# A change to a kernel

A Trainium2 kernel in Tile for eight cores. Each change is traced through the code before it is run; then its result is given, and at the end why.

## The inputs

From the reference program:

~~~python
kernel_name = 'mk_adaln_d1_jaxref_r4_392f64'
~~~

The reference program's inputs, by name, type and shape, before any split over the cores:

~~~text
L0_attn_x: bfloat16 [8, 512, 256]
L0_attn_gamma_h: bfloat16 [256]
L0_attn_wq_h: bfloat16 [256, 512]
L0_attn_wkv_h: bfloat16 [256, 1024]
L0_attn_wo_h: bfloat16 [512, 256]
L0_attn_ln_g: bfloat16 [256]
L0_attn_ln_b: bfloat16 [256]
L0_attn_wqkv_l: bfloat16 [256, 1536]
L0_attn_wo_l: bfloat16 [512, 256]
L0_attn_rt_q: bfloat16 [256]
L0_attn_rt_kv: bfloat16 [256]
L0_ffn_W_fc: bfloat16 [1024, 256]
L0_ffn_W_proj: bfloat16 [256, 1024]
L0_c: bfloat16 [8, 256]
L0_wmod: bfloat16 [256, 1536]
~~~

## The kernel

This version passes the check below.

~~~python
import contextlib
import ml_dtypes
import numpy as np
import concourse.bass as bass
import concourse.tile as tile
from concourse import mybir
from concourse.replica_groups import get_cc_xor_peer_info
F32 = mybir.dt.float32
BF = mybir.dt.bfloat16
ACT = mybir.ActivationFunctionType
ALU = mybir.AluOpType
AX = mybir.AxisListType
NT, D, H, DH, INNER, NSEL, FF = 512, 256, 8, 64, 512, 256, 1024
NB = NT // 128
EPS = 1e-5
BETA, THRESHOLD, STEPS = 0.9, 1.0, 5
NEG = -1e30
TIE = -1e-37
def input_shard_spec():
    ax = ("core_a", "core_b", "hbm")
    return {"L0_attn_x": (ax, None, None), "L0_c": (ax, None), "L0_ffn_W_fc": (ax, None), "L0_ffn_W_proj": (None, ax)}
def _spike_count(y):
    mem, n = 0.0, 0
    for _ in range(STEPS):
        mem = BETA * mem + y - (1.0 if mem > THRESHOLD else 0.0) * THRESHOLD
        n += mem > THRESHOLD
    return n
def _spike_thresholds():
    out = []
    for k in range(1, STEPS + 1):
        lo, hi = 0.0, 2.0 * THRESHOLD
        for _ in range(100):
            mid = 0.5 * (lo + hi)
            lo, hi = (mid, hi) if _spike_count(mid) < k else (lo, mid)
        out.append(lo)
    return out
C_ID, C_IOTA, C_TIE, C_NM, C_SEL = 0, 128, 384, 1280, 1792
C_END = C_SEL + 5 * 128 + 4
def _constants():
    c = np.zeros((128, C_END), np.float32)
    p = np.arange(128)
    c[:, C_ID : C_ID + 128] = np.eye(128)
    c[:, C_IOTA : C_IOTA + 256] = np.arange(256)[None]
    c[:, C_TIE : C_TIE + 896] = np.where(np.arange(896)[None] > p[:, None] + 384, TIE, 0.0)
    nm = c[:, C_NM : C_NM + 512].reshape(128, 4, 2, 64)
    for b in range(NB):
        if b + 1 < NB:
            nm[64:, b, :, 4 + b + 1] = 1.0
        if b >= 1:
            nm[:64, b, :, 8 + b - 1] = 1.0
    mask = c[:, C_SEL : C_SEL + 640].reshape(2, 64, 5, 128)
    for j in range(4):
        mask[:, 4 + j, j, 64:] = NEG
        mask[:, 8 + j, j, :64] = NEG
    c[:, C_SEL + 640 :].reshape(2, 64, 4)[:, :4] = np.eye(4)
    return c.astype(ml_dtypes.bfloat16)
def kernel(tc, ins, outs):
    nc = tc.nc
    out = outs[0]
    g = {k.removeprefix("L0_").removeprefix("attn_"): v for k, v in ins.items()}
    const_d = nc.inline_tensor(_constants(), name="own_consts")
    pe, dve, act, pool = nc.tensor, nc.vector, nc.scalar, nc.gpsimd
    with tc.sbuf_pool(name="w", bufs=1) as W, tc.psum_pool(name="ps", bufs=8) as PS:
        def sb(shape, dt, name):
            return W.tile(shape, dt, name=name)
        def bank(dt=F32, shape=(128, 512)):
            return PS.tile(list(shape), dt, name="ps", tag="ps")
        load = nc.sync.dma_start
        cT = sb([128, 2], BF, "cT")
        x = sb([128, NB, D], BF, "x")
        wmod = sb([128, 2, 6 * D], BF, "wmod")
        params = sb([128, 3, 2], BF, "params")
        rtc = sb([128, 2, 2], BF, "rtc")
        cst = sb([128, C_END], BF, "cst")
        wsh = sb([128, 2, D], BF, "wsh")
        wqkv = sb([128, 2, 3 * INNER], BF, "wqkv")
        wkvh = sb([128, 2, 2 * INNER], BF, "wkvh")
        wqh = sb([128, 2, INNER], BF, "wqh")
        wol = sb([128, 4, D], BF, "wol")
        woh = sb([128, 4, D], BF, "woh")
        xv = g["x"][0].rearrange("(n p) d -> p n d", p=128)
        wmv = g["wmod"].rearrange("(k p) n -> p k n", p=128)
        wqv = g["wqkv_l"].rearrange("(k p) n -> p k n", p=128)
        with nc.allow_non_contiguous_dma("256 two-byte elements"):
            load(cT[:], g["c"][0].rearrange("(k p) -> p k", p=128))
        load(cst[:, 0:128], const_d[:, 0:128])
        for hf in range(2):
            act.dma_start(x[:, 2 * hf : 2 * hf + 2], xv[:, 2 * hf : 2 * hf + 2])
        act.preload_act_table_set("natural_log_exp_and_others")
        load(wmod[:, :, : 2 * D], wmv[:, :, : 2 * D])
        with nc.allow_non_contiguous_dma("512 two-byte elements"):
            for i, n in enumerate(("rt_q", "rt_kv")):
                load(rtc[:, i, :], g[n].rearrange("(k p) -> p k", p=128))
        load(wsh[:, 0, :], g["ffn_W_fc"][:, :])
        load(wsh[:, 1, :].rearrange("p (k f) -> p k f", k=2), g["ffn_W_proj"].rearrange("(k p) f -> p k f", p=128))
        with nc.allow_non_contiguous_dma("768 two-byte elements"):
            for i, n in enumerate(("gamma_h", "ln_g", "ln_b")):
                load(params[:, i, :], g[n].rearrange("(k p) -> p k", p=128))
        load(cst[:, 128:], const_d[:, 128:])
        load(wqkv[:, :, : 2 * INNER], wqv[:, :, : 2 * INNER])
        load(wkvh[:], g["wkv_h"].rearrange("(k p) n -> p k n", p=128))
        load(wqh[:], g["wq_h"].rearrange("(k p) n -> p k n", p=128))
        load(wmod[:, :, 2 * D :], wmv[:, :, 2 * D :])
        load(wqkv[:, :, 2 * INNER :], wqv[:, :, 2 * INNER :])
        load(wol[:], g["wo_l"].rearrange("(k p) n -> p k n", p=128))
        load(woh[:], g["wo_h"].rearrange("(k p) n -> p k n", p=128))
        idb = cst[:, C_ID : C_ID + 128]
        iota = cst[:, C_IOTA : C_IOTA + 256]
        nm = cst[:, C_NM : C_NM + 512].rearrange("p (b r c) -> p b r c", b=4, r=2)
        sel = sb([128, 4, 5, 128], BF, "sel")
        eps = sb([128, 1], F32, "eps")
        pool.memset(eps[:], EPS)
        zero = sb([128, 1], F32, "zero")
        pool.memset(zero[:], 0.0)
        ones = sb([128, 128], BF, "ones")
        pool.memset(ones[:], 1.0)
        def rsqrt(dst, src, bias, n):
            t = sb([128, n], F32, dst.tensor.name + "_ln")
            act.activation(t[:], src, ACT.Ln, bias=bias, scale=1.0)
            act.activation(dst, t[:], ACT.Exp, bias=zero[:], scale=-0.5)
        idf = sb([128, 128], F32, "idf")
        sg = sb([128, 2], F32, "sg")
        sgh = sb([128, 2], BF, "sgh")
        xT = sb([128, 2, NT], BF, "xT")
        st1 = sb([128, NB, 6], F32, "st1")
        mv1 = sb([128, NB, 2], F32, "mv1")
        r1 = sb([128, NB], F32, "r1")
        nv = sb([128, NB], F32, "nv")
        nu = sb([128, NB], F32, "nu")
        sca = sb([128, 2, D], F32, "sca")
        wf = sb([128, 2, 2], F32, "wf")
        wd = sb([128, 2, 2, 2], F32, "wd")
        wp = sb([128, 3, 2, 2], BF, "wp")
        wsum = sb([128, 2], F32, "wsum")
        wgT = sb([128, 8, 4, 128], BF, "wgT")
        wmy = sb([128, 4, 128], BF, "wmy")
        par = sb([128, 6], F32, "par")
        S = sb([128, 2, NB], F32, "S")
        h = sb([128, NB, D], F32, "h")
        t1 = sb([128, NB, D], F32, "t1")
        sq = sb([128, D], F32, "sq")
        hs = sb([128, NB], F32, "hs")
        hss = sb([128, NB], F32, "hss")
        ms = sb([128, 2, NB], F32, "ms")
        rr = sb([128, 2, NB], F32, "rr")
        nmr = sb([128, NB], F32, "nmr")
        xl = sb([128, NB, D], BF, "xl")
        hr = sb([128, NB, D], BF, "hr")
        xlT = sb([128, 2, NT], BF, "xlT")
        v = sb([128, NB, H, DH + 1], BF, "v")
        hv = sb([128, 2, H, DH + 1], BF, "hv")
        nmh = sb([128, 2, 2, 64], BF, "nmh")
        PT = [sb([128, 4, 2, 384], BF, f"PT{j}") for j in range(NB)]
        every = sb([128, 8, NB, D], BF, "every")
        SR = {}
        def transpose_x(hf):
            ps = bank(BF)
            for k in range(2):
                for i in range(2):
                    pe.transpose(ps[:, (2 * k + i) * 128 : (2 * k + i + 1) * 128], x[:, 2 * hf + i, k * 128 : (k + 1) * 128], idb)
            act.copy(xT[:, :, hf * 256 : (hf + 1) * 256], ps[:].rearrange("p (k n) -> p k n", k=2))
        def mod_row(n):
            m1 = bank(F32, (128, D))
            for k in range(2):
                pe.matmul(m1[:], sgh[:, k : k + 1].to_broadcast([128, 128]), wmod[:, k, n * D : (n + 1) * D], start=k == 0, stop=k == 1)
            act.activation(sca[:, n, :], m1[:], ACT.Copy, bias=float(n))
        def center(b):
            dve.scalar_tensor_tensor(t1[:, b, :], x[:, b, :], mv1[:, b, 0:1], sca[:, 1, :], ALU.subtract, ALU.mult)
        def make_h(b):
            dve.scalar_tensor_tensor(h[:, b, :], t1[:, b, :], r1[:, b : b + 1], sca[:, 0, :], ALU.mult, ALU.add, accum_out=hs[:, b : b + 1])
            act.activation(sq[:], h[:, b, :], ACT.Square, accum_out=hss[:, b : b + 1])
        def warm_pe(n):
            ps = bank()
            for _ in range(n):
                pe.matmul(ps[:], ones[:], wmod[:, 0, 0:512], start=True, stop=True)
        def head():
            pool.tensor_copy(idf[:], idb)
            act.activation(sg[:], cT[:], ACT.Exp, bias=zero[:], scale=-1.0)
            transpose_x(0)
            for b in range(2):
                dve.bn_stats(st1[:, b, :], x[:, b, :])
            dve.tensor_scalar(sg[:], sg[:], 1.0, None, ALU.add)
            dve.reciprocal(sg[:], sg[:])
            dve.tensor_tensor(sgh[:], sg[:], cT[:], ALU.mult)
            for b in range(2, 4):
                dve.bn_stats(st1[:, b, :], x[:, b, :])
            for b in range(4):
                dve.bn_aggr(mv1[:, b, :], st1[:, b, :])
            rsqrt(r1[:], mv1[:, :, 1], eps[:], NB)
            pca = bank(F32, (128, 2))
            for k in range(2):
                for kk in range(2):
                    pe.matmul(pca[:, k : k + 1], wmod[:, kk, D + k * 128 : D + (k + 1) * 128], sgh[:, kk : kk + 1], start=kk == 0, stop=kk == 1)
            for r in range(2):
                dve.scalar_tensor_tensor(wf[:, r, :], pca[:], 1.0, rtc[:, r, :], ALU.add, ALU.mult)
            mod_row(1)
            mod_row(0)
            transpose_x(1)
            pool.tensor_copy(wp[:, 0], wf[:])
            pool.tensor_tensor(wd[:, 0], wf[:], wp[:, 0], ALU.subtract)
            pool.tensor_copy(wp[:, 1], wd[:, 0])
            pool.tensor_tensor(wd[:, 1], wd[:, 0], wp[:, 1], ALU.subtract)
            pool.tensor_copy(wp[:, 2], wd[:, 1])
            dve.tensor_scalar(nv[:], mv1[:, :, 1], -0.5, -0.5 * EPS, ALU.mult, ALU.add)
            dve.tensor_tensor(nu[:], r1[:], r1[:], ALU.mult)
            center(0)
            dve.tensor_tensor(nu[:], nu[:], nv[:], ALU.mult)
            center(1)
            dve.scalar_tensor_tensor(r1[:], nu[:], 1.5, r1[:], ALU.add, ALU.mult)
            make_h(0)
            make_h(1)
            center(2)
            psc = bank(F32, (128, NB + 1, 2))
            for b in (0, 1, NB, 2, 3):
                for k in range(2):
                    for n in range(3):
                        pe.matmul(psc[:, b, :], ones[:] if b == NB else xT[:, k, b * 128 : (b + 1) * 128], wp[:, n, :, k], start=(k, n) == (0, 0), stop=(k, n) == (1, 2))
            warm_pe(6)
            dve.tensor_copy(wsum[:], psc[:, NB, :])
            make_h(2)
            dve.tensor_tensor(S[:], mv1[:, :, 0].unsqueeze(1).to_broadcast([128, 2, NB]), wsum[:].unsqueeze(2).to_broadcast([128, 2, NB]), ALU.mult)
            center(3)
            dve.tensor_tensor(S[:], psc[:, 0:NB, :].rearrange("p b r -> p r b"), S[:], ALU.subtract)
            make_h(3)
            dve.tensor_tensor(S[:], S[:], r1[:].unsqueeze(1).to_broadcast([128, 2, NB]), ALU.mult)
            for r in (1, 0):
                SR[r] = bank()
                for b in range(NB):
                    pe.transpose(SR[r][:, b * 128 : (b + 1) * 128], S[:, r, b : b + 1].to_broadcast([128, 128]), idf[:])
            ps = bank(BF)
            for i in range(4):
                pe.transpose(ps[:, i * 128 : (i + 1) * 128], wsh[:, i // 2, (i % 2) * 128 : (i % 2) * 128 + 128], idb)
            warm_pe(2)
            dve.tensor_tensor(ms[:, 0, :], hs[:], hs[:], ALU.mult)
            dve.scalar_tensor_tensor(ms[:, 0, :], hss[:], float(D), ms[:, 0, :], ALU.mult, ALU.subtract)
            dve.tensor_scalar(ms[:, 1, :], hss[:], float(D), 1e-24 * D, ALU.mult, ALU.max)
            dve.tensor_scalar(ms[:, 0, :], ms[:, 0, :], 0.0, EPS * D * D, ALU.max, ALU.add)
            act.activation(rr[:], ms[:], ACT.Ln, bias=zero[:], scale=1.0 / D**2)
            act.activation(rr[:], rr[:], ACT.Exp, bias=zero[:], scale=-0.5)
            dve.scalar_tensor_tensor(nmr[:], hs[:], -1.0 / D, rr[:, 0, :], ALU.mult, ALU.mult)
            for b in range(NB):
                if b % 2:
                    act.activation(xl[:, b, :], h[:, b, :], ACT.Identity, bias=nmr[:, b : b + 1], scale=rr[:, 0, b : b + 1])
                else:
                    dve.tensor_scalar(xl[:, b, :], h[:, b, :], rr[:, 0, b : b + 1], nmr[:, b : b + 1], ALU.mult, ALU.add)
            act.copy(wmy[:], ps[:].rearrange("p (i n) -> p i n", i=4))
            pool.tensor_copy(par[:], params[:].rearrange("p a k -> p (a k)"))
            for b in range(NB):
                pool.tensor_scalar(hr[:, b, :], h[:, b, :], rr[:, 1, b : b + 1], None, ALU.mult)
            ninc = cc.remote_dma_broadcast_einops(wgT[:].rearrange("p r i n -> p r (i n)"), wmy[:].rearrange("p i n -> p (i n)"), remote_sem=cc.sems[0], repeat="R p f -> S p R f")
            for k in range(2):
                ps = bank(BF)
                for b in range(NB):
                    pe.transpose(ps[:, b * 128 : (b + 1) * 128], xl[:, b, k * 128 : (k + 1) * 128], idb)
                act.activation(xlT[:, k, :], ps[:], ACT.Identity, bias=par[:, 4 + k : 5 + k], scale=par[:, 2 + k : 3 + k])
            mask = cst[:, C_SEL : C_SEL + 640]
            for i in range(4):
                pool.tensor_tensor(sel[:, i].rearrange("p j m -> p (j m)"), mask, cst[:, C_SEL + 640 + i : C_SEL + 641 + i].to_broadcast([128, 640]), ALU.add)
            pool.memset(v[:, :, :, DH : DH + 1], 1.0)
            pool.memset(hv[:, :, :, DH : DH + 1], 1.0)
            pool.memset(nmh[:], 0.0)
            for j in range(NB):
                lo, hi = (128 if j == 0 else 64), (256 if j == NB - 1 else 320)
                pool.memset(PT[j][:, :, :, 0:lo], 0.0)
                pool.memset(PT[j][:, :, :, hi:384], 0.0)
            cc.wait_inc(cc.sems[0], ninc, acquire=[wgT[:]])
            for r in range(1, 8):
                pool.memset(every[:, r].rearrange("p n d -> p (n d)").bitcast(mybir.dt.uint32), 0)
        everyone = (mybir.EngineType.PE, mybir.EngineType.DVE, mybir.EngineType.Activation, mybir.EngineType.Pool)
        with tc.collective(replica_groups=[list(range(8))], shared_outs=[wgT[:]], sems=1) as cc:
            with tc.manual_schedule(engines=set(everyone)):
                head()
        qT = sb([128, 4, NT], BF, "qT")
        kT = sb([128, 4, NT], BF, "kT")
        def light_qk(i):
            for dst, c0 in ((qT, 0), (kT, INNER)):
                ps = bank()
                for k in range(2):
                    pe.matmul(ps[:], wqkv[:, k, c0 + i * 128 : c0 + (i + 1) * 128], xlT[:, k, :], start=k == 0, stop=k == 1)
                act.copy(dst[:, i, :], ps[:])
        def light_v(b):
            ps = bank()
            for k in range(2):
                pe.matmul(ps[:], xlT[:, k, b * 128 : (b + 1) * 128], wqkv[:, k, 2 * INNER :], start=k == 0, stop=k == 1)
            act.copy(v[:, b, :, 0:DH], ps[:].rearrange("p (h d) -> p h d", h=H))
        P = {}
        junk = sb([128, NT], BF, "junk")
        def route(r):
            s, srow = S[:, r, :], SR[r]
            rank = sb([128, NB], F32, f"rank{r}")
            Pr = sb([128, NB, NSEL], BF, f"P{r}")
            for b in range(NB):
                u = C_TIE + 384 - 128 * b
                dve.scalar_tensor_tensor(junk[:], srow[:], s[:, b : b + 1], cst[:, u : u + NT], ALU.subtract, ALU.is_gt, accum_out=rank[:, b : b + 1])
                dve.tensor_scalar(Pr[:, b, :], iota, rank[:, b : b + 1], None, ALU.is_equal)
            P[r] = Pr
        rT = {}
        def gather(r):
            t = sb([128, 2, NSEL], BF, f"rT{r}")
            ps = bank()
            for k in range(2):
                for b in range(NB):
                    pe.matmul(ps[:, k * 256 : (k + 1) * 256], hr[:, b, k * 128 : (k + 1) * 128], P[r][:, b, :], start=b == 0, stop=b == NB - 1)
            for k in range(2):
                act.activation(t[:, k, :], ps[:, k * 256 : (k + 1) * 256], ACT.Copy, scale=par[:, k : k + 1])
            rT[r] = t
        PqT = sb([128, 2, NT], BF, "PqT")
        def scatter_matrix(*rbs):
            for rb in rbs:
                ps = bank(BF)
                for b in range(NB):
                    pe.transpose(ps[:, b * 128 : (b + 1) * 128], P[0][:, b, rb * 128 : (rb + 1) * 128], idb)
                dve.tensor_copy(PqT[:, rb, :], ps[:])
        hqT = sb([128, 4, NSEL], BF, "hqT")
        hkT = sb([128, 4, NSEL], BF, "hkT")
        def heavy_proj(dst, wt, r, parts=(0, 1)):
            for i in [2 * p for p in parts]:
                ps = bank()
                for ii in range(2):
                    c0 = (i + ii) * 128
                    for k in range(2):
                        pe.matmul(ps[:, ii * 256 : (ii + 1) * 256], wt[:, k, c0 : c0 + 128], rT[r][:, k, :], start=k == 0, stop=k == 1)
                act.copy(dst[:, i : i + 2, :], ps[:].rearrange("p (i n) -> p i n", i=2))
        def heavy_v(*bs):
            for b in bs:
                ps = bank()
                for k in range(2):
                    pe.matmul(ps[:], rT[1][:, k, b * 128 : (b + 1) * 128], wkvh[:, k, INNER:], start=k == 0, stop=k == 1)
                act.copy(hv[:, b, :, 0:DH], ps[:].rearrange("p (h d) -> p h d", h=H))
        col = sb([128, 8], F32, "col")
        gab = sb([128, 2, 2], F32, "gab")
        sgn = sb([128, 2, 2], F32, "sgn")
        ga = sb([128, D], F32, "ga")
        dgb = sb([128, 2, 128], BF, "dgb")
        def cond2():
            pcol = bank(F32, (128, 8))
            for n in range(8):
                c0 = 2 * D + n * 128
                for k in range(2):
                    pe.matmul(pcol[:, n : n + 1], wmod[:, k, c0 : c0 + 128], sgh[:, k : k + 1], start=k == 0, stop=k == 1)
            act.copy(col[:], pcol[:])
            dve.tensor_scalar(col[:, 4:6], col[:, 4:6], 1.0, None, ALU.add)
            for n, c0, mul in ((0, 0, 1.0), (1, 6, 1.0 / STEPS)):
                act.activation(gab[:, n, :], col[:, c0 : c0 + 2], ACT.Abs)
                dve.tensor_scalar(sgn[:, n, :], col[:, c0 : c0 + 2], 0.0, None, ALU.is_ge)
                dve.tensor_scalar(sgn[:, n, :], sgn[:, n, :], 2.0 * mul, -mul, ALU.mult, ALU.add)
                dve.scalar_tensor_tensor(gab[:, n, :], gab[:, n, :], 0.25, sgn[:, n, :], ALU.max, ALU.mult)
        def cond3():
            pga = bank(F32, (128, D))
            for k in range(2):
                pe.transpose(pga[:, k * 128 : (k + 1) * 128], gab[:, 0, k : k + 1].to_broadcast([128, 128]), idf[:])
            act.copy(ga[:], pga[:])
            for k in range(2):
                dve.tensor_scalar(dgb[:, k, :], idb, gab[:, 1, k : k + 1], None, ALU.mult)
            for w in (woh, wol):
                pool.tensor_tensor(w[:], w[:], ga[:].unsqueeze(1).to_broadcast([128, 4, D]), ALU.mult)
        hp = lambda r: slice(r * 64, r * 64 + 64)
        def st_pair():
            return [bank(F32, (128, 2, 256)) for _ in range(2)]
        def recip(o):
            rec = W.tile([128, 4], F32, name="rec", tag="rec", bufs=4)
            dve.reciprocal(rec[:], o[:, :, DH])
            return rec
        def finish(o, dst, rec=None):
            rec = rec or recip(o)
            dve.tensor_tensor(dst.rearrange("p (h d) -> p h d", h=4), o[:, :, 0:DH], rec[:].unsqueeze(2).to_broadcast([128, 4, DH]), ALU.mult)
        aug = sb([128, NT], BF, "aug")
        osb = sb([128, NB, INNER], BF, "osb")
        oT = sb([128, NB, 4, 128], BF, "oT")
        def light_max(j, gg):
            st = st_pair()
            for ii in range(2):
                i = gg * 2 + ii
                for w in (2 * j, 2 * j + 1):
                    k0, k1 = max(w - 1, 0), min(w + 2, 8)
                    n = (k1 - k0) * 64
                    for r in range(2):
                        o = st[r][(w % 2) * 64 : (w % 2) * 64 + 64, ii, :]
                        q = qT[hp(r), i, w * 64 : w * 64 + 64]
                        pe.matmul(o[:, 0:n], q, kT[hp(r), i, k0 * 64 : k1 * 64], start=True, stop=True)
                        if n < 192:
                            pe.matmul(o[:, n:192], q, kT[hp(r), i, w * 64 : w * 64 + 64], start=True, stop=True)
            for r in range(2):
                dve.tensor_reduce(nm[:, j, r, gg * 2 : gg * 2 + 2], st[r][:, :, 0:192], AX.X, ALU.max, negate=True)
        def light_aug(j):
            ps = bank(BF, (128, 128))
            pe.transpose(ps[:], nm[:, j].rearrange("p r c -> p (r c)"), idb)
            act.copy(aug[:, j * 128 : (j + 1) * 128], ps[:])
        def light_exp(j, gg):
            q0, q1 = max(128 * j - 64, 0), min(128 * j + 192, NT)
            o0 = 64 + q0 - (128 * j - 64)
            n = q1 - q0
            st = st_pair()
            for ii in range(2):
                i = gg * 2 + ii
                for r in range(2):
                    pe.matmul(st[r][:, ii, 0:n], kT[hp(r), i, j * 128 : (j + 1) * 128], qT[hp(r), i, q0:q1], start=True, stop=False)
                for r in range(2):
                    pe.matmul(st[r][:, ii, 0:n], sel[hp(r), i, j, :], aug[hp(r), q0:q1], start=False, stop=True)
            for r in range(2):
                act.activation(PT[j][:, gg * 2 : gg * 2 + 2, r, o0 : o0 + n], st[r][:, :, 0:n], ACT.Exp, bias=zero[:], scale=DH**-0.5)
        def light_out_mm(j, gg):
            o = bank(F32, (128, 4, DH + 1))
            for hh in range(4):
                hd = gg * 4 + hh
                src = [jj for jj in (j - 1, j, j + 1) if 0 <= jj < NB]
                for n, jj in enumerate(src):
                    c0 = 128 + (j - jj) * 128
                    pe.matmul(o[:, hh, :], PT[jj][:, hd // 2, hd % 2, c0 : c0 + 128], v[:, jj, hd, :], start=n == 0, stop=n == len(src) - 1)
            return o, osb[:, j, gg * 256 : (gg + 1) * 256]
        def light_out(j):
            for gg in range(2):
                finish(*light_out_mm(j, gg))
        def light_outT_mm(j):
            ps = bank(BF)
            for i in range(4):
                pe.transpose(ps[:, i * 128 : (i + 1) * 128], osb[:, j, i * 128 : (i + 1) * 128], idb)
            return ps
        def light_outT_copy(j, ps):
            dve.tensor_copy(oT[:, j], ps[:].rearrange("p (i n) -> p i n", i=4))
        def light_outT(j):
            light_outT_copy(j, light_outT_mm(j))
        augh = sb([128, NSEL], BF, "augh")
        PTh = [sb([128, 4, 2, NSEL], BF, f"PTh{j}") for j in range(2)]
        hosb = sb([128, 2, INNER], BF, "hosb")
        hoT = sb([128, 2, 4, 128], BF, "hoT")
        ho = sb([128, 2, D], BF, "ho")
        def heavy_max(j, gg):
            st = st_pair()
            for ii in range(2):
                for r in range(2):
                    pe.matmul(st[r][:, ii, :], hqT[hp(r), gg * 2 + ii, j * 128 : (j + 1) * 128], hkT[hp(r), gg * 2 + ii, :], start=True, stop=True)
            for r in range(2):
                dve.tensor_reduce(nmh[:, j, r, gg * 2 : gg * 2 + 2], st[r][:], AX.X, ALU.max, negate=True)
        def heavy_aug(j):
            ps = bank(BF, (128, 128))
            pe.transpose(ps[:], nmh[:, j].rearrange("p r c -> p (r c)"), idb)
            act.copy(augh[:, j * 128 : (j + 1) * 128], ps[:])
        def heavy_exp(j, gg):
            st = st_pair()
            for ii in range(2):
                i = gg * 2 + ii
                for r in range(2):
                    pe.matmul(st[r][:, ii, :], hkT[hp(r), i, j * 128 : (j + 1) * 128], hqT[hp(r), i, :], start=True, stop=False)
                for r in range(2):
                    pe.matmul(st[r][:, ii, :], sel[hp(r), i, 4, :], augh[hp(r), :], start=False, stop=True)
            for r in range(2):
                act.activation(PTh[j][:, gg * 2 : gg * 2 + 2, r, :], st[r][:], ACT.Exp, bias=zero[:], scale=DH**-0.5)
        def heavy_out(j):
            for gg in range(2):
                o = bank(F32, (128, 4, DH + 1))
                for hh in range(4):
                    hd = gg * 4 + hh
                    for n in range(2):
                        pe.matmul(o[:, hh, :], PTh[n][:, hd // 2, hd % 2, j * 128 : (j + 1) * 128], hv[:, n, hd, :], start=n == 0, stop=n == 1)
                finish(o, hosb[:, j, gg * 256 : (gg + 1) * 256])
        def heavy_outT(j):
            ps = bank(BF)
            for i in range(4):
                pe.transpose(ps[:, i * 128 : (i + 1) * 128], hosb[:, j, i * 128 : (i + 1) * 128], idb)
            dve.tensor_copy(hoT[:, j], ps[:].rearrange("p (i n) -> p i n", i=4))
        def heavy_wo(j):
            ps = bank()
            for i in range(4):
                pe.matmul(ps[:, 0:D], hoT[:, j, i, :], woh[:, i, :], start=i == 0, stop=i == 3)
            dve.tensor_copy(ho[:, j, :], ps[:, 0:D])
        def middle():
            route(1)
            light_qk(0)
            route(0)
            gather(1)
            light_qk(1)
            light_max(0, 0)
            heavy_proj(hkT, wkvh, 1, [0])
            light_max(1, 0)
            light_qk(2)
            gather(0)
            light_qk(3)
            heavy_proj(hkT, wkvh, 1, [1])
            light_max(0, 1)
            light_max(1, 1)
            heavy_proj(hqT, wqh, 0, [0])
            cond2()
            light_aug(0)
            heavy_proj(hqT, wqh, 0, [1])
            light_v(0)
            light_aug(1)
            heavy_max(0, 0)
            heavy_max(0, 1)
            light_exp(0, 0)
            light_v(1)
            heavy_max(1, 0)
            light_exp(0, 1)
            heavy_max(1, 1)
            heavy_aug(0)
            heavy_v(0)
            light_max(2, 0)
            light_max(2, 1)
            heavy_v(1)
            heavy_aug(1)
            light_v(2)
            heavy_exp(0, 0)
            heavy_exp(0, 1)
            light_max(3, 0)
            light_max(3, 1)
            light_aug(2)
            scatter_matrix(0)
            heavy_exp(1, 0)
            heavy_exp(1, 1)
            light_aug(3)
            light_v(3)
            light_exp(1, 0)
            light_exp(1, 1)
            scatter_matrix(1)
            cond3()
            heavy_out(0)
            light_exp(2, 0)
            heavy_out(1)
            light_exp(2, 1)
            heavy_outT(0)
            light_out(0)
            heavy_outT(1)
            light_exp(3, 0)
            heavy_wo(0)
            light_out(1)
            light_exp(3, 1)
            heavy_wo(1)
            light_outT(0)
            attn_sum(0)
            attn_out(0)
            ln2(0)
            light_out(2)
            light_outT(1)
            attn_sum(1)
            attn_out(1)
            ln2(1)
        hn = sb([128, NB, D], BF, "hn")
        h2T = sb([128, 2, NT], BF, "h2T")
        z = sb([128, NB, 8, 128], BF, "z")
        zr = sb([128, NB, 8, 128], BF, "zr")
        yb = sb([128, NB, 2, 128], BF, "yb")
        ind = sb([128, NB, STEPS, 2, 128], BF, "ind")
        mine = every[:, 0]
        th = _spike_thresholds()
        X2 = {}
        x2s = sb([128, NB, D], F32, "x2s")
        def attn_sum(b):
            X2[b] = x2 = bank(F32, (128, D))
            pe.matmul(x2[:], idb, x[:, b, :], start=True, stop=False)
            for rb in range(2):
                pe.matmul(x2[:], PqT[:, rb, b * 128 : (b + 1) * 128], ho[:, rb, :], start=False, stop=False)
        def attn_out(b):
            for i in range(4):
                pe.matmul(X2[b][:], oT[:, b, i, :], wol[:, i, :], start=False, stop=i == 3)
        st3 = sb([128, NB, 6], F32, "st3")
        mv3 = sb([128, NB, 2], F32, "mv3")
        ln3 = sb([128, NB], F32, "ln3")
        r3 = sb([128, NB], F32, "r3")
        def ln2(b):
            dve.bn_stats(st3[:, b, :], X2[b][:])
            dve.bn_aggr(mv3[:, b, :], st3[:, b, :])
            bs = slice(b, b + 1)
            act.copy(x2s[:, b, :], X2[b][:])
            act.activation(ln3[:, bs], mv3[:, b, 1:2], ACT.Ln, bias=eps[:], scale=1.0)
            act.activation(r3[:, bs], ln3[:, bs], ACT.Exp, bias=zero[:], scale=-0.5)
            dve.tensor_scalar(hn[:, b, :], x2s[:, b, :], mv3[:, b, 0:1], r3[:, bs], ALU.subtract, ALU.mult)
        tok = lambda b: slice(b * 128, (b + 1) * 128)
        def ln2_T(b):
            ps = [bank(BF, (128, 128)) for _ in range(2)]
            for k in range(2):
                pe.transpose(ps[k][:], hn[:, b, k * 128 : (k + 1) * 128], idb)
            dve.tensor_scalar(h2T[:, 0, tok(b)], ps[0][:], col[:, 4:5], col[:, 2:3], ALU.mult, ALU.add)
            act.activation(h2T[:, 1, tok(b)], ps[1][:], ACT.Identity, bias=col[:, 3:4], scale=col[:, 5:6])
        def ffn1(b):
            for gg in range(2):
                ps = bank(F32, (128, 4, 128))
                for ff in range(4):
                    for k in range(2):
                        pe.matmul(ps[:, ff, :], wgT[:, 4 * gg + ff, k, :], h2T[:, k, tok(b)], start=k == 0, stop=k == 1)
                f = slice(4 * gg, 4 * gg + 4)
                act.activation(zr[:, b, f, :], ps[:], ACT.Relu)
                dve.tensor_tensor(z[:, b, f, :], zr[:, b, f, :], zr[:, b, f, :], ALU.mult)
        def ffn2(b):
            ps = bank(F32, (128, 2, 128))
            for k in range(2):
                for f in range(8):
                    pe.matmul(ps[:, k, :], wgT[:, f, 2 + k, :], z[:, b, f, :], start=f == 0, stop=f == 7)
            act.copy(yb[:, b], ps[:])
        def compare(b):
            for i, thr in enumerate(th):
                dve.tensor_scalar(ind[:, b, i], yb[:, b], thr, None, ALU.is_gt)
        def spikes(b):
            ps = bank(F32, (128, D))
            for k in range(2):
                for m in range(STEPS):
                    pe.matmul(ps[:, k * 128 : (k + 1) * 128], ind[:, b, m, k, :], dgb[:, k, :], start=m == 0, stop=m == STEPS - 1)
            dve.tensor_tensor(mine[:, b, :], ps[:], x2s[:, b], ALU.add)
        def end():
            ln2_T(0)
            light_out(3)
            attn_sum(2)
            light_outT(2)
            ffn1(0)
            light_outT(3)
            attn_out(2)
            ln2(2)
            ln2_T(1)
            attn_sum(3)
            attn_out(3)
            ln2(3)
            ffn1(1)
            ffn2(0)
            ln2_T(2)
            compare(0)
            ffn1(2)
            ln2_T(3)
            ffn2(1)
            compare(1)
            ffn1(3)
            spikes(0)
            ship(0)
            ffn2(2)
            compare(2)
            spikes(1)
            ship(1)
            ffn2(3)
            compare(3)
            spikes(2)
            ship(2)
            spikes(3)
            ship(3)
        pieces = ((0, 1), (1, 1), (2, 1), (3, 1))
        with tc.collective(replica_groups=[list(range(8))], shared_outs=[every[:, 1:]], sems=len(pieces) + 1) as cc:
            def ship(p):
                bl = slice(pieces[p][0], sum(pieces[p]))
                ov = out.rearrange("r (n p) d -> p r n d", p=128)
                for arm in tc.SwitchCoreId([mybir.EngineType.Pool, mybir.EngineType.SP]):
                    rank = arm.logical % 8
                    peer = lambda r: get_cc_xor_peer_info(arm.logical - rank + r, r, node_id_4=arm.node_id_4)
                    if rank == 0:
                        if p == 0:
                            cc.wait_entry_barrier(synchronizes=[every[:, 1:]])
                        cc.wait_inc(cc.sems[p], sum(peer(r).peer_dma_mask.bit_count() for r in range(1, 8)), acquire=[every[:, 1:, bl, :]])
                        for b in range(bl.start, bl.stop):
                            load(ov[:, :, b], every[:, :, b])
                    else:
                        to = peer(rank)
                        cc.remote_dma(
                            every[:, rank, bl, :],
                            mine[:, bl, :],
                            remote_sem=cc.sems[p],
                            pid=to.peer_pid,
                            routing_id=to.peer_routing_id,
                            dma_engine_mask=to.peer_dma_mask,
                            local_sem=cc.sems[-1],
                        )
                        if p == len(pieces) - 1:
                            cc.wait_inc(cc.sems[-1], len(pieces) * to.peer_dma_mask.bit_count(), acquire_for_writing=[mine], block_collective=True)
            with tc.manual_schedule(engines={mybir.EngineType.PE, mybir.EngineType.SP}):
                middle()
                end()
~~~

## The check

Each version is built for the chip and then run in the instruction-level simulator with its race detector on. The run must end, and the outputs must be finite and agree with the reference within bounds. A version can fail by a data race, a semaphore race, a deadlock, NaN or inf, wrong values, a read of memory that it has not written, or a refusal by the build. The simulator fills memory that was never written with NaN and refuses most reads of bytes that still belong to an earlier tile. Tile gives a tile its slot at its first write; tiles of one tag take their slots in the order in which the code first writes them, while other ready work may be reordered; a deadlock over slots is found when the kernel is built.

## Change 1, to the kernel above

~~~diff
--- before.py
+++ after.py
@@ -165,7 +165,7 @@
                 pe.matmul(m1[:], sgh[:, k : k + 1].to_broadcast([128, 128]), wmod[:, k, n * D : (n + 1) * D], start=k == 0, stop=k == 1)
             act.activation(sca[:, n, :], m1[:], ACT.Copy, bias=float(n))
         def center(b):
-            dve.scalar_tensor_tensor(t1[:, b, :], x[:, b, :], mv1[:, b, 0:1], sca[:, 1, :], ALU.subtract, ALU.mult)
+            (dve if b < 2 else pool).scalar_tensor_tensor(t1[:, b, :], x[:, b, :], mv1[:, b, 0:1], sca[:, 1, :], ALU.subtract, ALU.mult)
         def make_h(b):
             dve.scalar_tensor_tensor(h[:, b, :], t1[:, b, :], r1[:, b : b + 1], sca[:, 0, :], ALU.mult, ALU.add, accum_out=hs[:, b : b + 1])
             act.activation(sq[:], h[:, b, :], ACT.Square, accum_out=hss[:, b : b + 1])
@@ -173,6 +173,16 @@
             ps = bank()
             for _ in range(n):
                 pe.matmul(ps[:], ones[:], wmod[:, 0, 0:512], start=True, stop=True)
+        P = [sb([128, NB, NSEL], BF, f"P{r}") for r in range(2)]
+        junk = sb([128, NT], BF, "junk")
+        rank = sb([128, 2, NB], F32, "rank")
+        def rank_block(r, b):
+            u = C_TIE + 384 - 128 * b
+            dve.scalar_tensor_tensor(junk[:], SR[r][:], S[:, r, b : b + 1], cst[:, u : u + NT], ALU.subtract, ALU.is_gt, accum_out=rank[:, r, b : b + 1])
+            dve.tensor_scalar(P[r][:, b, :], iota, rank[:, r, b : b + 1], None, ALU.is_equal)
+        def route(r, bs=range(NB)):
+            for b in bs:
+                rank_block(r, b)
         def head():
             pool.tensor_copy(idf[:], idb)
             act.activation(sg[:], cT[:], ACT.Exp, bias=zero[:], scale=-1.0)
@@ -186,7 +196,6 @@
                 dve.bn_stats(st1[:, b, :], x[:, b, :])
             for b in range(4):
                 dve.bn_aggr(mv1[:, b, :], st1[:, b, :])
-            rsqrt(r1[:], mv1[:, :, 1], eps[:], NB)
             pca = bank(F32, (128, 2))
             for k in range(2):
                 for kk in range(2):
@@ -194,6 +203,7 @@
             for r in range(2):
                 dve.scalar_tensor_tensor(wf[:, r, :], pca[:], 1.0, rtc[:, r, :], ALU.add, ALU.mult)
             mod_row(1)
+            rsqrt(r1[:], mv1[:, :, 1], eps[:], NB)
             mod_row(0)
             transpose_x(1)
             pool.tensor_copy(wp[:, 0], wf[:])
@@ -201,6 +211,8 @@
             pool.tensor_copy(wp[:, 1], wd[:, 0])
             pool.tensor_tensor(wd[:, 1], wd[:, 0], wp[:, 1], ALU.subtract)
             pool.tensor_copy(wp[:, 2], wd[:, 1])
+            center(2)
+            center(3)
             dve.tensor_scalar(nv[:], mv1[:, :, 1], -0.5, -0.5 * EPS, ALU.mult, ALU.add)
             dve.tensor_tensor(nu[:], r1[:], r1[:], ALU.mult)
             center(0)
@@ -209,7 +221,6 @@
             dve.scalar_tensor_tensor(r1[:], nu[:], 1.5, r1[:], ALU.add, ALU.mult)
             make_h(0)
             make_h(1)
-            center(2)
             psc = bank(F32, (128, NB + 1, 2))
             for b in (0, 1, NB, 2, 3):
                 for k in range(2):
@@ -219,7 +230,6 @@
             dve.tensor_copy(wsum[:], psc[:, NB, :])
             make_h(2)
             dve.tensor_tensor(S[:], mv1[:, :, 0].unsqueeze(1).to_broadcast([128, 2, NB]), wsum[:].unsqueeze(2).to_broadcast([128, 2, NB]), ALU.mult)
-            center(3)
             dve.tensor_tensor(S[:], psc[:, 0:NB, :].rearrange("p b r -> p r b"), S[:], ALU.subtract)
             make_h(3)
             dve.tensor_tensor(S[:], S[:], r1[:].unsqueeze(1).to_broadcast([128, 2, NB]), ALU.mult)
@@ -248,11 +258,13 @@
             for b in range(NB):
                 pool.tensor_scalar(hr[:, b, :], h[:, b, :], rr[:, 1, b : b + 1], None, ALU.mult)
             ninc = cc.remote_dma_broadcast_einops(wgT[:].rearrange("p r i n -> p r (i n)"), wmy[:].rearrange("p i n -> p (i n)"), remote_sem=cc.sems[0], repeat="R p f -> S p R f")
-            for k in range(2):
-                ps = bank(BF)
-                for b in range(NB):
-                    pe.transpose(ps[:, b * 128 : (b + 1) * 128], xl[:, b, k * 128 : (k + 1) * 128], idb)
-                act.activation(xlT[:, k, :], ps[:], ACT.Identity, bias=par[:, 4 + k : 5 + k], scale=par[:, 2 + k : 3 + k])
+            pt = [bank(BF) for _ in range(2)]
+            for b in range(NB):
+                for k in range(2):
+                    pe.transpose(pt[k][:, b * 128 : (b + 1) * 128], xl[:, b, k * 128 : (k + 1) * 128], idb)
+            rank_block(1, 0)
+            act.activation(xlT[:, 0, :], pt[0][:], ACT.Identity, bias=par[:, 4:5], scale=par[:, 2:3])
+            dve.tensor_scalar(xlT[:, 1, :], pt[1][:], par[:, 3:4], par[:, 5:6], ALU.mult, ALU.add)
             mask = cst[:, C_SEL : C_SEL + 640]
             for i in range(4):
                 pool.tensor_tensor(sel[:, i].rearrange("p j m -> p (j m)"), mask, cst[:, C_SEL + 640 + i : C_SEL + 641 + i].to_broadcast([128, 640]), ALU.add)
@@ -283,17 +295,6 @@
             for k in range(2):
                 pe.matmul(ps[:], xlT[:, k, b * 128 : (b + 1) * 128], wqkv[:, k, 2 * INNER :], start=k == 0, stop=k == 1)
             act.copy(v[:, b, :, 0:DH], ps[:].rearrange("p (h d) -> p h d", h=H))
-        P = {}
-        junk = sb([128, NT], BF, "junk")
-        def route(r):
-            s, srow = S[:, r, :], SR[r]
-            rank = sb([128, NB], F32, f"rank{r}")
-            Pr = sb([128, NB, NSEL], BF, f"P{r}")
-            for b in range(NB):
-                u = C_TIE + 384 - 128 * b
-                dve.scalar_tensor_tensor(junk[:], srow[:], s[:, b : b + 1], cst[:, u : u + NT], ALU.subtract, ALU.is_gt, accum_out=rank[:, b : b + 1])
-                dve.tensor_scalar(Pr[:, b, :], iota, rank[:, b : b + 1], None, ALU.is_equal)
-            P[r] = Pr
         rT = {}
         def gather(r):
             t = sb([128, 2, NSEL], BF, f"rT{r}")
@@ -465,7 +466,7 @@
                 pe.matmul(ps[:, 0:D], hoT[:, j, i, :], woh[:, i, :], start=i == 0, stop=i == 3)
             dve.tensor_copy(ho[:, j, :], ps[:, 0:D])
         def middle():
-            route(1)
+            route(1, range(1, NB))
             light_qk(0)
             route(0)
             gather(1)
@@ -609,8 +610,8 @@
             attn_out(3)
             ln2(3)
             ffn1(1)
+            ln2_T(2)
             ffn2(0)
-            ln2_T(2)
             compare(0)
             ffn1(2)
             ln2_T(3)
~~~

### Trace

**Step 1, the hunks in order.**
- `center(b)`: `b` 2 and 3 move to `pool`. It reads `x`, `mv1`, `sca[:, 1]` and writes `t1`, all SBUF.
- New `P`, `junk`, `rank`, `rank_block`, `route(r, bs)` before `head`. They read `SR`, `S`, `cst`, `iota`.
- `rsqrt(r1...)` moves from before `pca` to after `mod_row(1)`.
- `center(2)` and `center(3)` move up, after the last `wp` copy.
- The xl transposes: two banks `pt[0]`, `pt[1]` open together, block loop outermost. `rank_block(1, 0)` is added, and the copy for `k=1` goes to `dve`.
- The old `P`, `junk`, `route` are removed.
- `middle` calls `route(1, range(1, NB))`.
- `end`: `ln2_T(2)` goes before `ffn2(0)`.

**Step 2, center on the Pool engine.** The operands are `x[:, b, :]` (bf16 SBUF), `mv1[:, b, 0:1]` (fp32 [128,1]), `sca[:, 1, :]` (fp32 SBUF) and `t1[:, b, :]` (fp32 SBUF). Could one be PSUM, which the Trainium skill's PSUM page forbids to GpSimd? No: all four are made by `sb(...)`. The opcode takes a subtract and a multiply with a per-partition scalar and no `accum_out`. The Trainium skill does not list which engines take this opcode. The operands themselves are ordinary ones for the engine, and `pool.tensor_scalar(hr...)` elsewhere takes a pointer scalar. A small doubt about the builder remains.

**Step 3, who writes what the moved center reads.** `mv1[:, 2]` and `mv1[:, 3]` are written by `dve.bn_aggr` in the loop over 4, before. `sca[:, 1]` is written by the activation inside `mod_row(1)`, which precedes `center(2)` in the code. `x` blocks 2 and 3 arrive by the second `act.dma_start`. The result `t1[:, 2]` is read by `dve` in `make_h(2)`, and `t1[:, 3]` in `make_h(3)`, both later. The pair now crosses Pool to DVE, and tracked tiles carry that wait. `center` needs no `r1`, so the later correction of `r1` does not affect it.

**Step 4, can the fixed engine order close a cycle in head?** Pool order: idf, wp copies, center 2, center 3, then par, hr.
- Pool waits on ACT's `sca[:, 1]`. ACT waits on PE's `m1`, and PE on `sgh` from DVE, all earlier than any use of `t1[:, 2]`.
- PE's `psc` matmuls need `wp[:, 2]`, which stands ahead of the centers on Pool.
- DVE's `make_h(2)` waits for Pool. Pool at that point waits for nothing that DVE issues later.

The graph is acyclic, since each wait points to an instruction earlier in the text.

**Step 5, rsqrt moved.** The Ln reads `mv1[:, :, 1]`, the Exp writes `r1`. First reader of `r1`: `dve.tensor_tensor(nu[:], r1[:], r1[:], ALU.mult)`, which stands after `mod_row(0)`, `transpose_x(1)` and the wp lines. `rsqrt` is still before it. ACT now does the `sca[:, 1]` copy first, which depends on PE after `pca`. `wf` on DVE reads `pca` and does not need `r1`. Nothing upstream of `mod_row(1)` reads `r1`, so the move is closed by that `nu` line.

**Step 6, slots of tag `ps` in head.** First writes in order: x transpose (1), `pca` (2), `m1` (3), `m1` (4), x transpose (5), `psc` (6), warm (7), `SR[1]` (8), `SR[0]` (9), wsh transposes (10), warm (11), `pt[0]` (12), `pt[1]` (13). The pool has 8.
- The ninth needs one release: the first x transpose is read by an `act.copy` far earlier.
- The tenth and eleventh can take the slots of `pca` or the `m1` tiles, whose readers stand earlier.
- At 12 and 13 the long-lived ones are `SR[1]`, `SR[0]` and the wsh tile. The wsh tile's reader `act.copy(wmy...)` is before `pt` in the text. At least five slots are free or freeable, with two needed.

The first write of `pt[0]` is b=0,k=0 and of `pt[1]` is b=0,k=1, so the order agrees with the calls.

**Step 7, the interleaved transposes.** b=0: `pt[0][:, 0:128]` and `pt[1][:, 0:128]` from `xl[:, 0, 0:128]` and `xl[:, 0, 128:256]`. b=2: columns 256:384. b=3: columns 384:512. Every column of both banks is written once. Do they clear one another? A bf16 transpose never accumulates, and the two are in separate banks. Each bank is one 128×512 bf16 tile of 1 KiB, within 2 KiB. Each is read only after its four transposes; ACT reads bank `pt[0]` and DVE bank `pt[1]`, so the two readers share no bank.

**Step 8, the DVE form of xlT.** Before, for k=1: bias `par[:, 5:6]`, scale `par[:, 3:4]`. Now `tensor_scalar(xlT[:, 1, :], pt[1][:], par[:, 3:4], par[:, 5:6], ALU.mult, ALU.add)`: multiply by column 3, add column 5. `par` is "p (a k)", so column 3 is ln_g k=1 and column 5 ln_b k=1. Both scalars are fp32, as the Trainium skill's VectorE page demands of two [P,1] scalars. There is one PSUM tensor input and the output is bf16 in SBUF. `par` is written by Pool earlier in the text.

**Step 9, rank_block(1, 0) in head.** `SR[1]` is filled by PE transposes of the final `S`, earlier. `S[:, 1, 0:1]` is the value after the multiply by `r1`. `u = 128 + 256 + 384 - 0 = 768`, slice 768:1280, inside the TIE region 384:1280. For b=3, u = 384, slice 384:896. These are the old values. `cst[:, 128:]` comes from an SP load that waits for nothing in head. `iota` is in the same load. One PSUM tensor (`SR`) and one SBUF tensor (`cst`): only one from PSUM. `rank[:, 1, 0:1]` is written by the accumulator before `tensor_scalar` reads it; that same-engine read-after-write needs a semaphore by the VectorE page, and the tracked tile `rank` provides the dependency.

**Step 10, is every rank block done exactly once?** Head: (1,0). `route(1, range(1, NB))`: (1,1), (1,2), (1,3). `route(0)`: 0..3. `gather(1)` reads `P[1][:, b]` for b 0..3, all written. `scatter_matrix` reads `P[0]`, after `route(0)`. `rank_block` looks up `SR[r]` at its call, when the dict holds it. `ship` assigns its own local `rank`, so the tensor `rank` of the outer function is not disturbed.

**Step 11, names and space.** `P0`, `P1`, `junk` keep their shapes. `rank` is 32 bytes in place of two 16-byte tiles. No growth worth a sum.

**Step 12, the tail.** PE order is now `ffn1(1)`, `ln2_T(2)`, `ffn2(0)`. `ln2_T(2)` reads `hn[:, 2]` from `ln2(2)`, which is earlier and depends on `X2[2]`, complete after `attn_out(2)`. Does that depend on `ffn2(0)`? No. Its two small banks are read at once into `h2T` by DVE and ACT. Live at that point at most: `X2[3]`, two `ffn1(1)` banks, two of `ln2_T(2)`, one for `ffn2(0)`: 6 of 8. `ffn1(2)` still follows `ln2_T(2)`, and `compare(0)` still follows `ffn2(0)`.

**Step 13, weighing.** No fault was found. Writes keep preceding reads, slots suffice, and the arithmetic is the same up to bf16 rounding of one half of `xlT`. The riskiest new access is Pool's write of `t1[:, 2]` and `t1[:, 3]` read by DVE in `make_h`. It is closed by the tracked tile `t1` and by `center(2)` and `center(3)` standing after `mod_row(1)`. The remaining doubt is whether the builder takes that opcode on Pool. The forecast is a pass.

Verdict before the run: it passes the check (chance of passing: 88 in 100).

### Result

The version was refused by the build.

~~~text
ValueError: I-234: Engine Pool is invalid for TensorScalarPtr instruction. Must be DVE. A scalar_tensor_tensor runs only on the Vector engine (DVE), and the compiler refuses the program. Use nc.vector.scalar_tensor_tensor
~~~

## Trying a fix

The message refuses a scalar_tensor_tensor on Pool: it lowers to TensorScalarPtr in a form that only DVE takes. The changed line of `center`, `(dve if b < 2 else pool).scalar_tensor_tensor(...)`, picks `pool` when `b` is 2 or 3, so the calls `center(2)` and `center(3)` in `head` each build the forbidden instruction. Every other printed scalar_tensor_tensor, those of `rank_block` and `make_h` included, is on `dve`. A repair has to supply the same (x - mean) * sca for those two blocks from instructions that Pool takes, because moving them off DVE was the aim. Pool already runs `tensor_scalar` with a [128,1] scalar for `hr` and `tensor_tensor` for `wd`. The subtract can go into `t1` as fp32 and the multiply can follow in place. The branch belongs in `center`, the only place that picks the engine.

~~~diff
--- before.py
+++ after.py
@@ -166,5 +166,9 @@
             act.activation(sca[:, n, :], m1[:], ACT.Copy, bias=float(n))
         def center(b):
-            (dve if b < 2 else pool).scalar_tensor_tensor(t1[:, b, :], x[:, b, :], mv1[:, b, 0:1], sca[:, 1, :], ALU.subtract, ALU.mult)
+            if b < 2:
+                dve.scalar_tensor_tensor(t1[:, b, :], x[:, b, :], mv1[:, b, 0:1], sca[:, 1, :], ALU.subtract, ALU.mult)
+            else:
+                pool.tensor_scalar(t1[:, b, :], x[:, b, :], mv1[:, b, 0:1], None, ALU.subtract)
+                pool.tensor_tensor(t1[:, b, :], t1[:, b, :], sca[:, 1, :], ALU.mult)
         def make_h(b):
             dve.scalar_tensor_tensor(h[:, b, :], t1[:, b, :], r1[:, b : b + 1], sca[:, 0, :], ALU.mult, ALU.add, accum_out=hs[:, b : b + 1])
~~~

Both new Pool instructions are of kinds that the passing kernel already builds on Pool, with SBUF operands only. The intermediate is fp32, so the values should agree. The in-place multiply keeps each partition on its own core, and the tracked tile `t1` orders the pair and the later read in `make_h`. No tile is added. The refusal may have hidden a fault in the rest of the change, such as the two open `pt` banks or the moved `ln2_T(2)`, but slots and order recount well there. Chance of passing: 91 in 100.

The patched version passed the check.

The run confirms that Pool takes the `tensor_scalar` and the `tensor_tensor` and that the rest of the change passes with them, though no hunk was tested alone; the patched version was not run on a chip. The patch cures the fault for the check and keeps blocks 2 and 3 on Pool. It gives up the single instruction: each of those blocks now takes two.

## Why change 1 failed

The deciding rule comes from the message: `scalar_tensor_tensor` belongs to the Vector engine alone. Shapes, data order and memory space play no part, since every operand is in SBUF. Before the change `center` issued on `dve` for all four blocks, which kept the rule from applying.

On a chip. The build refuses this version, so no program exists and nothing reaches a chip.

The trace in hindsight. Step 2 went wrong. It reached the right line and then leaned on `pool.tensor_scalar(hr...)`: that operation takes one tensor and a pointer scalar, while `scalar_tensor_tensor` takes a second tensor as well. Legal operands were taken as nearly settling a legal opcode. Step 13 called this the remaining doubt, yet the forecast still gave 88.

The printed kernel held a hint, not a proof. Every other `scalar_tensor_tensor` in it is issued on `dve`, while Pool gets `tensor_copy`, `tensor_tensor`, `tensor_scalar` and `memset`.

Steps 3 and 4 analyse the order of Pool instructions that the build did not accept, so they could not decide this result. They do bear on the patched version, which keeps `center(2)` and `center(3)` at the same places on Pool and passed. The recount of slots in step 6 and of the slice `u` in step 9 holds. Step 8 overstates the VectorE page, which asks only that two [P, 1] scalars share a dtype and not that they be fp32; both come from the fp32 tile `par`, so its conclusion stands.

To carry over. When a change moves an instruction to another engine, check that the engine accepts that very operation, apart from whether it can reach the operands. `scalar_tensor_tensor` is refused on Pool, even though a `tensor_scalar` with a pointer scalar and a `tensor_tensor` pass there.
